# A change to a kernel

A Trainium2 kernel in raw Bass for eight cores. Each change is traced through the code before it is run; then its result is given, and at the end why.

## The inputs

The reference program's inputs, by name, type and shape, before any split over the cores:

~~~text
dense_ctx: float32 [512, 16]
ids: int32 [512, 64]
tbl_0: float32 [12500, 16]
tbl_1: float32 [1000, 16]
tbl_2: float32 [1000, 16]
tbl_3: float32 [125000, 16]
tbl_4: float32 [12500, 16]
tbl_5: float32 [1250, 16]
tbl_6: float32 [12500, 16]
tbl_7: float32 [125000, 16]
tbl_8: float32 [1000, 16]
tbl_9: float32 [1250, 16]
tbl_10: float32 [125000, 16]
tbl_11: float32 [12500, 16]
tbl_12: float32 [1250, 16]
tbl_13: float32 [125000, 16]
tbl_14: float32 [1250, 16]
tbl_15: float32 [1000, 16]
tbl_16: float32 [1250, 16]
tbl_17: float32 [1250, 16]
tbl_18: float32 [12500, 16]
tbl_19: float32 [1000, 16]
tbl_20: float32 [12500, 16]
tbl_21: float32 [12500, 16]
tbl_22: float32 [12500, 16]
tbl_23: float32 [125000, 16]
tbl_24: float32 [1250, 16]
tbl_25: float32 [12500, 16]
tbl_26: float32 [125000, 16]
tbl_27: float32 [1000, 16]
tbl_28: float32 [1250, 16]
tbl_29: float32 [1000, 16]
tbl_30: float32 [125000, 16]
tbl_31: float32 [1250, 16]
tbl_32: float32 [125000, 16]
tbl_33: float32 [12500, 16]
tbl_34: float32 [125000, 16]
tbl_35: float32 [1000, 16]
tbl_36: float32 [1250, 16]
tbl_37: float32 [1000, 16]
tbl_38: float32 [12500, 16]
tbl_39: float32 [12500, 16]
tbl_40: float32 [1250, 16]
tbl_41: float32 [125000, 16]
tbl_42: float32 [125000, 16]
tbl_43: float32 [12500, 16]
tbl_44: float32 [1250, 16]
tbl_45: float32 [1000, 16]
tbl_46: float32 [12500, 16]
tbl_47: float32 [125000, 16]
tbl_48: float32 [12500, 16]
tbl_49: float32 [1000, 16]
tbl_50: float32 [125000, 16]
tbl_51: float32 [12500, 16]
tbl_52: float32 [12500, 16]
tbl_53: float32 [1000, 16]
tbl_54: float32 [12500, 16]
tbl_55: float32 [1250, 16]
tbl_56: float32 [1000, 16]
tbl_57: float32 [1000, 16]
tbl_58: float32 [1000, 16]
tbl_59: float32 [1250, 16]
tbl_60: float32 [12500, 16]
tbl_61: float32 [1250, 16]
tbl_62: float32 [1250, 16]
tbl_63: float32 [1000, 16]
W_top1: float32 [400, 512]
b_top1: float32 [512]
W_top2: float32 [512, 256]
b_top2: float32 [256]
W_top3: float32 [256, 1]
L0_rec_W0: float32 [4096, 128]
L0_rec_W1: float32 [8192, 128]
L0_rec_W2: float32 [8192, 128]
~~~

## The kernel

This version passes the check below.

~~~python
from contextlib import ExitStack
import numpy as np
import concourse.bass as bass
from concourse import mybir
ALU = mybir.AluOpType
ACT = mybir.ActivationFunctionType
AX = mybir.AxisListType
F32 = mybir.dt.float32
F32R = mybir.dt.float32r
I32 = mybir.dt.int32
CORES = 8
P = 128
B = 512
S = B // CORES
F = 64
D = 16
N = 128
TS = P // D
TILES = S // TS
H1, H2 = 512, 256
BLOCK = 32
GROUPS = [[0], [1], [2, 3], [4, 5], [6, 7]]
NG = len(GROUPS)
GROUP_OF = {t: g for g, tiles in enumerate(GROUPS) for t in tiles}
WIDE = max(len(tiles) for tiles in GROUPS) * P
WIDTH = [len(tiles) * P for tiles in GROUPS]
LOOKUPS = [len(tiles) * TS // 2 for tiles in GROUPS]
LOOKUP0 = [sum(LOOKUPS[:g]) for g in range(NG)]
TURN = 4
NT0 = BLOCK // 2 + 1
WARMUP = 7
TURN_LEAD = 2
TURNED = [1, 2, 3, 4, 8, 12, 16]
ZBUFS = 9
ZHBUFS = 4
SPLIT = [
    [],
    [],
    [16],
    [9, 10, 11, 12, 13, 14, 15, 16],
    [0, 2, 3, 6, 7, 8, 9, 10, 11, 12, 13, 14, 15, 16],
]
POOL_PRODUCTS = [[] for _ in GROUPS]
SPLITS = [(g, n) for g in range(NG) for n in SPLIT[g]]
SPLIT_INDEX = {gn: e for e, gn in enumerate(SPLITS)}
Z_INDEX = {}
for g in range(NG):
    for n in range(NT0):
        Z_INDEX[g, n] = sum((n in POOL_PRODUCTS[g]) == (m in POOL_PRODUCTS[h]) for h, m in Z_INDEX)
POOL_Z = [sum(len(POOL_PRODUCTS[h]) for h in range(g)) for g in range(NG + 1)]
DVE_Z = [g * NT0 - POOL_Z[g] for g in range(NG + 1)]
QUAD = 4
QUADS = F // QUAD
SLOTS = TILES * QUADS
YBANKS = 5
TMPS = 4
ROLES = [
    "DDFPPDPVPDPPDVPD",
    "FPDPPVPDPDPVPDPD",
    "FDPDPVPDPDPDPDPD",
    "FDPDPVPDPDPDPDPD",
    "FDPDPVPDPDPDPDPD",
    "FDPDPVPDPDPDPDPD",
    "FDPDPDPDPDPDPDDD",
    "FPPDPDPDPDVDVVDD",
]
ROLE = "".join(ROLES)
FIRST_D = [t * QUADS + ROLES[t].index("D") for t in range(TILES)]
ADD_LAG = 3
CHUNKS = 8
CH = F // CHUNKS
AHEAD = 3
WHOLE_QUADS = 11
EARLY = -1
HIGH_AT = [-1, -1, -1, -1, -1, 0, 7, 9]
LOW_AT = [-1, -1, 0, 3, 1, 6, 9, 11]
HIGH_ORDER = sorted(range(CHUNKS), key=lambda c: HIGH_AT[c])
LOW_ORDER = sorted(range(CHUNKS), key=lambda c: LOW_AT[c])
HIGH0_AFTER = 3
BASE1_AT = 0
PRODUCTS0_AFTER = 7
W0_SUM1_AFTER = 6
def spread(g, head, tail):
    first, last = GROUPS[g - 1][0] * QUADS + head, (GROUPS[g - 1][-1] + 1) * QUADS - tail
    return [first + j * (last - first) // (STEPS - 1) for j in range(STEPS)]
LO_LAG, L0_LAG = 2, 5
STEPS = NT0 + L0_LAG
HEAD = [None, 5, 1, 5, 0]
TAIL = [None, 5, 5, 5, 5]
STEP_SLOT = [None] + [spread(g, HEAD[g], TAIL[g]) for g in range(1, NG)]
POOL_LEAD = 2
POOL_PRODUCTS_AT = {}
for g in range(1, NG):
    for n in POOL_PRODUCTS[g]:
        POOL_PRODUCTS_AT.setdefault(STEP_SLOT[g][n] - POOL_LEAD, []).append((g, n))
W0_HI_SLOT, W0_LO_SLOT = 22, 25
HALVES = 5
HALVES_SLOT = [None] + [GROUPS[g][0] * QUADS - HALVES for g in range(1, NG)]
XT_AT = [None, 4, 1, 5, 0]
XT_SLOT = [None] + [GROUPS[g - 1][0] * QUADS + XT_AT[g] for g in range(1, NG)]
FOLD_SLOTS = [7, 8, 9, 10]
H1_SLOT = 11
G_SLOT = 13
BD_SLOT = 12
SH = S // 2
LIN1_BEFORE = 1
H1_BEFORE = 0
L2_FROM = 126
L2_STEP = 5
COLS = P // SH
LOOKUP_FROM = {2: 0, 3: 12, 4: 30}
LOOKUP_SLOT = {}
for g in LOOKUP_FROM:
    for k in range(LOOKUPS[g]):
        LOOKUP_SLOT.setdefault(LOOKUP_FROM[g] + k, []).append((g, k))
EARLY_LOOKUPS = [(g, k) for g in range(NG) if g not in LOOKUP_FROM for k in range(LOOKUPS[g])]
def acc_ops():
    ops = [(k, 0, k) for k in range(SLOTS) if ROLE[k] == "D"]
    ops += [(v_slot(k), 1, k) for k in range(SLOTS) if ROLE[k] == "V"]
    return [k for _, _, k in sorted(ops)]
def v_slot(k):
    return min(k + ADD_LAG, (k // QUADS + 1) * QUADS - 1)
ACC_INDEX = {k: e for e, k in enumerate(acc_ops())}
ACT_QUADS = [k for k in range(SLOTS) if ROLE[k] != "D"]
ACT_INDEX = {k: e for e, k in enumerate(ACT_QUADS)}
SECOND = [t * QUADS + ROLES[t].index("P") for t in range(TILES)]
POOL_QUADS = [k for k in range(SLOTS) if ROLE[k] == "P" and k not in SECOND]
CHAIN = {k: sum(m // QUADS == k // QUADS and m < k for m in POOL_QUADS) % 2 for k in POOL_QUADS}
CHAIN_INDEX = {k: sum(m < k and CHAIN[m] == CHAIN[k] for m in POOL_QUADS) for k in POOL_QUADS}
TMP_QUADS = [k for k in range(SLOTS) if ROLE[k] in "PV" and k not in SECOND]
TMP_INDEX = {k: e for e, k in enumerate(TMP_QUADS)}
CHUNKS_AT = {}
for c in range(CHUNKS):
    CHUNKS_AT.setdefault(min(k for k in range(WHOLE_QUADS, 2 * QUADS) if k % QUADS * QUAD // CH == c), []).append(c)
L2_FIELDS = {s: range(min(F, (s - L2_FROM) * L2_STEP), min(F, (s - L2_FROM + 1) * L2_STEP)) for s in range(L2_FROM, SLOTS)}
L2_LATE = range(min(F, max(0, SLOTS - L2_FROM) * L2_STEP), F)
W2_SLOT, W2_STEP = 34, 3
def accs_by(t):
    return sum(k < t * QUADS for k in ACC_INDEX)
def adds_by(t, chain):
    return sum(k < t * QUADS and CHAIN[k] == chain for k in POOL_QUADS)
def acts_by(t):
    return sum(k < t * QUADS for k in ACT_QUADS)
def tower(nc, tables, ids, mask, mask2, eye, eye2, eye4, w0a, w0b, w1, w2, dense, wt1, wt1d, bt1, wt2, bt2, wt3, y):
    with ExitStack() as ctx:
        def sb(name, shape, dt=F32):
            return ctx.enter_context(nc.sbuf_tensor(name, shape, dt))
        def psum(name, shape):
            return ctx.enter_context(nc.psum_tensor(name, shape, F32))
        def sem(name):
            return ctx.enter_context(nc.semaphore(name))
        ids_sb = sb("ids_sb", [P, S // 2 + 1], I32)
        idx = sb("idx", [P, S // 2], I32)
        raw = sb("raw", [P, S // 2, D])
        ident = sb("ident", [P, P])
        ident2 = sb("ident2", [P, S])
        ident4 = sb("ident4", [P, SH])
        ones = sb("ones", [1, S])
        mask_sb = sb("mask_sb", [P, TS])
        half_mask = sb("half_mask", [P, TS // 2])
        xa = sb("xa", [P, 2, WIDE])
        xb = sb("xb", [P, 2, WIDE])
        xa_turned = sb("xa_turned", [P, TURN - 1, WIDE])
        xb_turned = sb("xb_turned", [P, TURN, WIDE])
        w0 = sb("w0", [P, NT0, N])
        w0_hi = sb("w0_hi", [P, NT0, N], F32R)
        w0_lo = sb("w0_lo", [P, NT0, N], F32R)
        w1_hi = sb("w1_hi", [P, F * N], F32R)
        w1_lo = sb("w1_lo", [P, F * N], F32R)
        w2_sb = sb("w2_sb", [P, F, N])
        gbuf = sb("gbuf", [P, F, S])
        z = sb("z", [P, ZBUFS, WIDE])
        z_hi = sb("z_hi", [P, ZHBUFS, WIDE], F32R)
        z_lo = sb("z_lo", [P, ZHBUFS, WIDE], F32R)
        h0_hi = sb("h0_hi", [P, 2, WIDE], F32R)
        h0_lo = sb("h0_lo", [P, 2, WIDE], F32R)
        xs = sb("xs", [P, TILES, F])
        xs_hi = sb("xs_hi", [P, TILES, F], F32R)
        xs_lo = sb("xs_lo", [P, TILES, F], F32R)
        bd_hi = sb("bd_hi", [P, 2, TS // 2, F], F32R)
        bd_lo = sb("bd_lo", [P, 2, TS // 2, F], F32R)
        acc_d = sb("acc_d", [P, 2, QUAD * N])
        acc_p = sb("acc_p", [P, 2, 2, QUAD * N])
        tmp = sb("tmp", [P, TMPS, QUAD * N])
        h1 = sb("h1", [P, 2, N])
        h1_hi = sb("h1_hi", [P, 2, N], F32R)
        h1_lo = sb("h1_lo", [P, 2, N], F32R)
        h0sum = sb("h0sum", [P, S])
        h1sum = sb("h1sum", [P, S])
        h0_whole = sb("h0_whole", [P, P])
        h2sum = sb("h2sum", [P, S])
        dense_t = sb("dense_t", [D, S])
        bt1_sb = sb("bt1_sb", [P, H1 // P])
        y_half = sb("y_half", [P, 1])
        y_sb = sb("y_sb", [1, S])
        yq = psum("yq", [P, YBANKS, QUAD * N])
        l0bank = psum("l0bank", [P, 512])
        gx = psum("gx", [P, 512])
        small = psum("small", [P, 512])
        ids_in = sem("ids_in")
        idx_ready = sem("idx_ready")
        lookups_issued = sem("lookups_issued")
        warmup_ready = sem("warmup_ready")
        ones_ready = sem("ones_ready")
        looked_up = [sem(f"looked_up{g}") for g in range(NG)]
        consts_in = sem("consts_in")
        w0_in = [sem("w0_in0"), sem("w0_in1")]
        w0_sum0, w0_sum1 = sem("w0_sum0"), sem("w0_sum1")
        w0_hi_ready = sem("w0_hi_ready")
        w0_lo_ready = sem("w0_lo_ready")
        w1_in = [sem(f"w1_in{c}") for c in range(CHUNKS)]
        w1_hi_ready = sem("w1_hi_ready")
        w1_lo_ready = sem("w1_lo_ready")
        w2_in = sem("w2_in")
        top_in = sem("top_in")
        base_act = sem("base_act")
        base1_act = sem("base1_act")
        base_dve = sem("base_dve")
        base_in = [None, None] + [sem(f"base_in{g}") for g in range(2, NG)]
        turned = sem("turned")
        z_ready = sem("z_ready")
        z_pool = sem("z_pool")
        z_used = sem("z_used")
        z_hi_ready = sem("z_hi_ready")
        z_lo_ready = sem("z_lo_ready")
        h0_whole_ready = sem("h0_whole_ready")
        h0_hi_ready = sem("h0_hi_ready")
        h0_lo_ready = sem("h0_lo_ready")
        h0_summed = sem("h0_summed")
        xt_ready = sem("xt_ready")
        xs_ready = sem("xs_ready")
        xs_hi_ready = sem("xs_hi_ready")
        xs_lo_ready = sem("xs_lo_ready")
        h1_hi_ready = sem("h1_hi_ready")
        h1_lo_ready = sem("h1_lo_ready")
        y_ready = sem("y_ready")
        act_quad = sem("act_quad")
        acc_half = sem("acc_half")
        pool_add = [sem("pool_add0"), sem("pool_add1")]
        fold = sem("fold")
        bd_ready = sem("bd_ready")
        g_ready = sem("g_ready")
        g_taken = sem("g_taken")
        l2_ready = sem("l2_ready")
        h2part_ready = sem("h2part_ready")
        h2turned = sem("h2turned")
        h2sum_ready = sem("h2sum_ready")
        lin1 = sem("lin1")
        hid1_act = sem("hid1_act")
        hid1_dve = sem("hid1_dve")
        lin2 = sem("lin2")
        y_half_ready = sem("y_half_ready")
        lin3 = sem("lin3")
        y_in_sbuf = sem("y_in_sbuf")
        y_out = sem("y_out")
        stage = [w2_sb[:, c * CH:(c + 1) * CH, :] for c in range(CHUNKS)]
        w0b_sb = gbuf[:].rearrange("p i s -> p (i s)")[:, 0:(NT0 - 2) * N].rearrange("p (t n) -> p t n", n=N)
        w0_flat, z_flat = w0[:].rearrange("p t n -> p (t n)"), z[:].rearrange("p b c -> p (b c)")
        wt1_sb = w0_flat[:, 0:3 * H1].rearrange("p (k f) -> p k f", f=H1)
        wt1d_sb = w0_flat[0:D, 3 * H1:4 * H1]
        wt2_sb, wt3_sb, hid1, hid2, h2part = (
            z_flat[:, a:b].rearrange("p (k f) -> p k f", f=f) for a, b, f in
            ((0, 1024, H2), (1024, 1152, P), (1152, 1408, S), (1408, 1536, P), (1536, 1792, N)))
        wt3_sb, hid2 = wt3_sb[:, 0, :], hid2[:, 0, :]
        bt2_sb = z_flat[0:1, 1792:1792 + H2]
        W0_PARTS = [(1, 6), (6, NT0 - 1)]
        l0acc, xt = l0bank[:, 0:WIDE], l0bank[:, WIDE:]
        g_halves = [gx[:, 0:TS // 2 * F], small[:, 512 - TS // 2 * F:]]
        l2_out = [l0bank[:, 0:N], gx[:, 0:N]]
        h2_out, lin2_out, y_out_bank = yq[:, YBANKS - 1, 0:S], small[:, 0:P], gx[0:1, 0:S]
        top_loads = [(wt1_sb, wt1), (wt1d_sb, wt1d), (wt2_sb, wt2), (bt1_sb[:], bt1), (bt2_sb, bt2),
                     (wt3_sb[0:S, :], wt3[0:1, :].to_broadcast([S, P])), (wt3_sb[S:P, :], wt3[1:2, :].to_broadcast([S, P])),
                     (dense_t[:], dense), (ident2[:], eye2), (ident4[:], eye4)]
        TOP_LOADED = 16 * len(top_loads)
        block = ctx.enter_context(nc.Block())
        def raw_cols(g, rows):
            k = LOOKUP0[g]
            return raw[rows, k:k + LOOKUPS[g], :].rearrange("p k d -> p (k d)")
        def base_pieces(g):
            half, buf = WIDTH[g] // 2, g % 2
            pieces = []
            for h in range(2):
                cols, r0 = slice(h * half, (h + 1) * half), h * F
                pieces += [(xa[0:F, buf, cols], raw_cols(g, slice(r0, r0 + F))),
                           (xb[0:F, buf, cols], raw_cols(g, slice(r0, r0 + F))),
                           (xa[F:P, buf, cols], raw_cols(g, slice(r0, r0 + F))),
                           (xb[F:F + BLOCK, buf, cols], raw_cols(g, slice(r0 + BLOCK, r0 + F))),
                           (xb[F + BLOCK:P, buf, cols], raw_cols(g, slice(r0, r0 + BLOCK)))]
            return pieces
        def wait_product(engine, g, n):
            if n in POOL_PRODUCTS[g]:
                engine.wait_ge(z_pool, Z_INDEX[g, n] + 1)
            else:
                engine.wait_ge(z_ready, Z_INDEX[g, n] + 1)
        def make_product(engine, nc_engine, g, n, done):
            a, b = (0, TURN) if n == NT0 - 1 else (n // TURN, n % TURN)
            cols, zi = slice(0, WIDTH[g]), g * NT0 + n
            if n > 0 or g > 0:
                engine.wait_ge(turned, g * len(TURNED) + sum(m <= n for m in TURNED))
            if zi >= ZBUFS:
                engine.wait_ge(z_used, zi - ZBUFS + 1)
            in_a = xa_turned[:, a - 1, cols] if a else xa[:, g % 2, cols]
            in_b = xb_turned[:, b - 1, cols] if b else xb[:, g % 2, cols]
            nc_engine.tensor_tensor(z[:, zi % ZBUFS, cols], in_a, in_b, ALU.mult).then_inc(done, 1)
        def wait_base(engine, g):
            if g == 0:
                engine.wait_ge(base_act, 5)
                engine.wait_ge(base_dve, 5)
            elif g == 1:
                engine.wait_ge(base1_act, 10)
            else:
                engine.wait_ge(base_in[g], 16 * 10)
        def every_other_pair(ap, odd):
            return ap.rearrange("p (a b m) n -> p a b (m n)", b=2, m=2)[:, :, odd, :]
        def quads(sl):
            return sl.rearrange("p (m n) -> p m n", n=N)
        @block.sync
        def _(sp):
            sp.dma_start(ids_sb[:], ids).then_inc(ids_in, 16)
            for part, (a, b) in enumerate(W0_PARTS):
                first, last = (0 if part == 0 else a), (b if part == 0 else NT0)
                sp.dma_start(w0[:, first:last, :], w0a[:, first:last, :]).then_inc(w0_in[part], 16)
                sp.dma_start(w0b_sb[:, a - 1:b - 1, :], w0b[:, a - 1:b - 1, :]).then_inc(w0_in[part], 16)
            sp.dma_start(ident[:], eye).then_inc(consts_in, 16)
            sp.dma_start(mask_sb[:], mask).then_inc(consts_in, 16)
            sp.dma_start(half_mask[:], mask2).then_inc(consts_in, 16)
            sp.wait_ge(lookups_issued, 1)
            for c in range(CHUNKS):
                if c >= AHEAD:
                    sp.wait_ge(w1_in[c - AHEAD], 16)
                sp.dma_start(stage[c], w1[:, c * CH:(c + 1) * CH, :]).then_inc(w1_in[c], 16)
            def bring_base(g):
                sp.wait_ge(looked_up[g], 16 * LOOKUPS[g])
                sp.wait_ge(z_ready, DVE_Z[g - 1])
                if POOL_Z[g - 1] > 0:
                    sp.wait_ge(z_pool, POOL_Z[g - 1])
                sp.wait_ge(xt_ready, g - 1)
                for out, in_ in base_pieces(g):
                    sp.dma_start(out, in_).then_inc(base_in[g], 16)
            bring_base(2)
            sp.wait_ge(y_ready, WHOLE_QUADS)
            sp.wait_ge(w1_hi_ready, CHUNKS)
            sp.wait_ge(w1_lo_ready, len(LOW_ORDER))
            bring_base(3)
            for e, c in enumerate(range(0, F, CH)):
                sp.wait_ge(y_ready, W2_SLOT + e * W2_STEP)
                for odd in range(2):
                    sp.dma_start(every_other_pair(w2_sb[:, c:c + CH, :], odd), every_other_pair(w2[:, c:c + CH, :], odd)).then_inc(w2_in, 16)
            bring_base(4)
            sp.wait_ge(z_used, NG * NT0)
            for out, in_ in top_loads:
                sp.dma_start(out, in_).then_inc(top_in, 16)
            sp.wait_ge(y_in_sbuf, 1)
            sp.dma_start(y, y_sb[:]).then_inc(y_out, 16)
            sp.wait_ge(y_out, 16)
        @block.gpsimd
        def _(pool):
            def lookup(g, k):
                col = LOOKUP0[g] + k
                nc.gpsimd.indirect_dma_start(out=raw[:, col, :], out_offset=None, in_=tables,
                                             in_offset=bass.IndirectOffsetOnAxis(ap=idx[:, col:col + 1], axis=0)
                                             ).then_inc(looked_up[g], 16)
            def block_diagonal(t):
                g = GROUP_OF[t]
                pool.wait_ge(xs_ready, g + 1)
                pool.wait_ge(xs_hi_ready, g + 1)
                if t == GROUPS[g][0]:
                    tiles = slice(t, t + len(GROUPS[g]))
                    nc.gpsimd.tensor_tensor(xs_lo[:, tiles, :], xs[:, tiles, :], xs_hi[:, tiles, :].bitcast(F32),
                                            ALU.subtract).then_inc(xs_lo_ready, 1)
                if t >= 2:
                    pool.wait_ge(g_ready, t - 1)
                pool.wait_ge(xs_lo_ready, g + 1)
                for out, in_ in ((bd_hi, xs_hi), (bd_lo, xs_lo)):
                    nc.gpsimd.tensor_tensor(out[:, t % 2], in_[:, t:t + 1, :].bitcast(F32).to_broadcast([P, TS // 2, F]),
                                            half_mask[:].unsqueeze(2).to_broadcast([P, TS // 2, F]), ALU.mult).then_inc(bd_ready, 1)
            def add(k):
                t = k // QUADS
                chain = CHAIN[k]
                pool.wait_ge(act_quad, ACT_INDEX[k] + 1)
                if CHAIN_INDEX[k] > 0:
                    pool.wait_ge(pool_add[chain], 16 * CHAIN_INDEX[k])
                nc.gpsimd.dma_start(acc_p[:, t % 2, chain, :], tmp[:, TMP_INDEX[k] % TMPS, :], accum_op=ALU.add
                                    ).then_inc(pool_add[chain], 16)
            def w0_sum_second():
                a, b = W0_PARTS[1]
                pool.wait_ge(w0_in[1], 32)
                nc.gpsimd.tensor_tensor(w0[:, a:b, :], w0[:, a:b, :], w0b_sb[:, a - 1:b - 1, :], ALU.add).then_inc(w0_sum1, 1)
            pool.wait_ge(ids_in, 16)
            nc.gpsimd.tensor_tensor(idx[:], ids_sb[:, 0:S // 2], ids_sb[:, S // 2:].to_broadcast([P, S // 2]), ALU.add).then_inc(idx_ready, 1)
            pool.wait_ge(idx_ready, 1)
            for n, (g, k) in enumerate(EARLY_LOOKUPS):
                if n == LOOKUPS[0]:
                    nc.gpsimd.memset(y_sb[:], 0.0).then_inc(lookups_issued, 1)
                if n == W0_SUM1_AFTER:
                    w0_sum_second()
                if n == PRODUCTS0_AFTER:
                    for m in POOL_PRODUCTS[0]:
                        if m == POOL_PRODUCTS[0][0]:
                            wait_base(pool, 0)
                        make_product(pool, nc.gpsimd, 0, m, z_pool)
                lookup(g, k)
            pool.wait_ge(consts_in, 16 * 3)
            for s in range(SLOTS):
                if s % QUADS == BD_SLOT:
                    block_diagonal(s // QUADS)
                for g, n in POOL_PRODUCTS_AT.get(s, ()):
                    if n == POOL_PRODUCTS[g][0]:
                        wait_base(pool, g)
                    make_product(pool, nc.gpsimd, g, n, z_pool)
                for g, k in LOOKUP_SLOT.get(s, ()):
                    lookup(g, k)
                if s in CHAIN:
                    add(s)
            for g in range(NG):
                pool.wait_ge(looked_up[g], 16 * LOOKUPS[g])
        @block.scalar
        def _(act):
            def copy(out, in_, done):
                nc.scalar.activation(out, in_, ACT.Copy).then_inc(done, 1)
            def w1_high(c):
                act.wait_ge(w1_in[c], 16)
                copy(w1_hi[:, c * CH * N:(c + 1) * CH * N], stage[c].rearrange("p i n -> p (i n)"), w1_hi_ready)
            def high(g):
                act.wait_ge(z_used, (g + 1) * NT0)
                if g >= 2:
                    act.wait_ge(y_ready, (GROUPS[g - 2][-1] + 1) * QUADS)
                copy(h0_hi[:, g % 2, 0:WIDTH[g]], l0acc[:, 0:WIDTH[g]], h0_hi_ready)
            def x_out(g):
                act.wait_ge(xt_ready, g + 1)
                n = len(GROUPS[g])
                tiles, x = slice(GROUPS[g][0], GROUPS[g][0] + n), xt[:, 0:n * F].rearrange("p (t i) -> p t i", i=F)
                copy(xs[:, tiles, :], x, xs_ready)
                act.wait_ge(xs_ready, g + 1)
                copy(xs_hi[:, tiles, :], xs[:, tiles, :], xs_hi_ready)
            def z_high(g, n):
                i = SPLIT_INDEX[g, n]
                wait_product(act, g, n)
                if i >= ZHBUFS:
                    act.wait_ge(z_used, SPLITS[i - ZHBUFS][0] * NT0 + SPLITS[i - ZHBUFS][1] + 1)
                copy(z_hi[:, i % ZHBUFS, 0:WIDTH[g]], z[:, (g * NT0 + n) % ZBUFS, 0:WIDTH[g]], z_hi_ready)
            def scale(k):
                t, q = k // QUADS, k % QUADS
                if ROLE[k] == "F" or k == SECOND[t]:
                    act.wait_ge(xs_ready, GROUP_OF[t] + 1)
                    if t >= 2:
                        act.wait_ge(fold, 4 * (t - 2) + 2)
                    out = acc_p[:, t % 2, 0 if ROLE[k] == "F" else 1, :]
                else:
                    m = TMP_INDEX[k]
                    if m >= TMPS:
                        before = TMP_QUADS[m - TMPS]
                        if ROLE[before] == "P":
                            act.wait_ge(pool_add[CHAIN[before]], 16 * (CHAIN_INDEX[before] + 1))
                        else:
                            act.wait_ge(acc_half, 2 * ACC_INDEX[before] + 2)
                    out = tmp[:, m % TMPS, :]
                act.wait_ge(y_ready, k + 1)
                for m in range(QUAD):
                    i = q * QUAD + m
                    ins = nc.scalar.activation(out[:, m * N:(m + 1) * N], yq[:, k % YBANKS, m * N:(m + 1) * N], ACT.Copy,
                                               scale=xs[:, t, i:i + 1])
                ins.then_inc(act_quad, 1)
            def g_out(t):
                act.wait_ge(g_ready, t + 1)
                for half in range(2):
                    s0 = t * TS + half * TS // 2
                    copy(gbuf[:, :, s0:s0 + TS // 2].rearrange("p i s -> p s i"), g_halves[half].rearrange("p (s i) -> p s i", i=F),
                         g_taken)
            def h1_high(t):
                act.wait_ge(fold, 4 * t + 4)
                if t >= 2:
                    act.wait_ge(g_ready, t - 1)
                copy(h1_hi[:, t % 2, :], h1[:, t % 2, :], h1_hi_ready)
            act.wait_ge(looked_up[0], 16 * LOOKUPS[0])
            for out, in_ in base_pieces(0)[1::2]:
                copy(out, in_, base_act)
            x_out(0)
            for e, c in enumerate(HIGH_ORDER):
                if e == HIGH0_AFTER:
                    act.wait_ge(z_used, NT0)
                    copy(h0_whole[:], l0acc[:, 0:P], h0_whole_ready)
                    high(0)
                if HIGH_AT[c] == EARLY:
                    w1_high(c)
            for s in range(SLOTS):
                t, q = s // QUADS, s % QUADS
                for c in HIGH_ORDER:
                    if HIGH_AT[c] == s:
                        w1_high(c)
                if s == BASE1_AT:
                    act.wait_ge(looked_up[1], 16 * LOOKUPS[1])
                    for out, in_ in base_pieces(1):
                        copy(out, in_, base1_act)
                if s == W0_HI_SLOT:
                    act.wait_ge(w0_sum0, 1)
                    act.wait_ge(w0_sum1, 1)
                    copy(w0_hi[:], w0[:], w0_hi_ready)
                if ROLE[s] != "D":
                    scale(s)
                if t >= 1 and q == H1_SLOT:
                    h1_high(t - 1)
                if t >= 1 and q == G_SLOT + 1:
                    g_out(t - 1)
                for g in range(1, NG):
                    if s == XT_SLOT[g]:
                        x_out(g)
                    for j in range(STEPS):
                        if s == STEP_SLOT[g][j] and j in SPLIT[g]:
                            z_high(g, j)
                    if s == HALVES_SLOT[g]:
                        high(g)
            h1_high(TILES - 1)
            act.wait_ge(l2_ready, 1)
            copy(h2part[:, 0, :], l2_out[0], h2part_ready)
            act.wait_ge(g_ready, TILES)
            copy(h1sum[:], small[:, 0:S], h2sum_ready)
            g_out(TILES - 1)
            act.wait_ge(l2_ready, 2)
            copy(h2part[:, 1, :], l2_out[1], h2part_ready)
            act.wait_ge(top_in, TOP_LOADED)
            for m in range(0, H1 // P, 2):
                act.wait_ge(lin1, m + 1)
                nc.scalar.activation(hid1[:, m, :], yq[:, m, 0:S], ACT.Relu, bias=bt1_sb[:, m:m + 1]).then_inc(hid1_act, 1)
        @block.vector
        def _(dve):
            def w0_sum_first():
                a, b = W0_PARTS[0]
                dve.wait_ge(w0_in[0], 32)
                nc.vector.tensor_tensor(w0[:, a:b, :], w0[:, a:b, :], w0b_sb[:, a - 1:b - 1, :], ALU.add).then_inc(w0_sum0, 1)
            def w1_low(c):
                cols = slice(c * CH * N, (c + 1) * CH * N)
                dve.wait_ge(w1_hi_ready, HIGH_ORDER.index(c) + 1)
                nc.vector.tensor_tensor(w1_lo[:, cols], stage[c].rearrange("p i n -> p (i n)"), w1_hi[:, cols].bitcast(F32),
                                        ALU.subtract).then_inc(w1_lo_ready, 1)
            def turn(g, n):
                cols = slice(0, WIDTH[g])
                if n < TURN:
                    out, in_, by = xb_turned[:, n - 1, cols], xb[:, g % 2, cols], n
                elif n == NT0 - 1:
                    out, in_, by = xb_turned[:, TURN - 1, cols], xb[:, g % 2, cols], n
                else:
                    out, in_, by = xa_turned[:, n // TURN - 1, cols], xa[:, g % 2, cols], -n
                nc.vector.stream_shuffle(out, in_, [(u + by) % BLOCK for u in range(BLOCK)]).then_inc(turned, 1)
            def product(g, n):
                if n == 0:
                    wait_base(dve, g)
                    if g >= 1 and POOL_Z[g] > 0:
                        dve.wait_ge(z_pool, POOL_Z[g])
                    for first in range(1, TURN_LEAD):
                        turn(g, first)
                if n not in POOL_PRODUCTS[g]:
                    make_product(dve, nc.vector, g, n, z_ready)
                if n + TURN_LEAD in TURNED:
                    turn(g, n + TURN_LEAD)
            def z_low(g, n):
                i, cols = SPLIT_INDEX[g, n], slice(0, WIDTH[g])
                dve.wait_ge(z_hi_ready, i + 1)
                nc.vector.tensor_tensor(z_lo[:, i % ZHBUFS, cols], z[:, (g * NT0 + n) % ZBUFS, cols],
                                        z_hi[:, i % ZHBUFS, cols].bitcast(F32), ALU.subtract).then_inc(z_lo_ready, 1)
            def low(g):
                cols = slice(0, WIDTH[g])
                dve.wait_ge(h0_hi_ready, g + 1)
                nc.vector.tensor_tensor(h0_lo[:, g % 2, cols], l0acc[:, cols], h0_hi[:, g % 2, cols].bitcast(F32),
                                        ALU.subtract).then_inc(h0_lo_ready, 1)
                first = GROUPS[g][0] * TS
                nc.vector.tensor_reduce(h0sum[:, first:first + WIDTH[g] // D], l0acc[:, cols].rearrange("p (s d) -> p s d", d=D),
                                        AX.X, ALU.add).then_inc(h0_summed, 1)
            def h1_low(t):
                dve.wait_ge(h1_hi_ready, t + 1)
                nc.vector.tensor_tensor(h1_lo[:, t % 2, :], h1[:, t % 2, :], h1_hi[:, t % 2, :].bitcast(F32),
                                        ALU.subtract).then_inc(h1_lo_ready, 1)
            def accumulate(k):
                t, q = k // QUADS, k % QUADS
                e, acc = ACC_INDEX[k], acc_d[:, t % 2, :]
                dve.wait_ge(y_ready, k + 1)
                if k == FIRST_D[t]:
                    dve.wait_ge(xs_ready, GROUP_OF[t] + 1)
                    if t >= 2:
                        dve.wait_ge(fold, 4 * (t - 1))
                    nc.vector.tensor_tensor(quads(acc), quads(yq[:, k % YBANKS, :]),
                                            xs[:, t, q * QUAD:(q + 1) * QUAD].unsqueeze(2).to_broadcast([P, QUAD, N]),
                                            ALU.mult).then_inc(acc_half, 2)
                    return
                for m in range(QUAD):
                    i, cols = q * QUAD + m, slice(m * N, (m + 1) * N)
                    if m % 2 == 0:
                        dve.wait_ge(acc_half, 2 * e - 1 + m // 2)
                    ins = nc.vector.scalar_tensor_tensor(out=acc[:, cols], in0=yq[:, k % YBANKS, cols], scalar=xs[:, t, i:i + 1],
                                                         in1=acc[:, cols], op0=ALU.mult, op1=ALU.add)
                    if m % 2 == 1:
                        ins.then_inc(acc_half, 1)
            def add(k):
                e, acc = ACC_INDEX[k], acc_d[:, (k // QUADS) % 2, :]
                dve.wait_ge(act_quad, ACT_INDEX[k] + 1)
                dve.wait_ge(acc_half, 2 * e)
                nc.vector.tensor_tensor(acc, acc, tmp[:, TMP_INDEX[k] % TMPS, :], ALU.add).then_inc(acc_half, 2)
            def fold_step(t, step):
                acc = acc_d[:, t % 2, :]
                if step < 2:
                    if step == 0:
                        dve.wait_ge(acc_half, 2 * accs_by(t + 1))
                        dve.wait_ge(act_quad, acts_by(t + 1))
                    else:
                        dve.wait_ge(fold, 4 * t + 1)
                    dve.wait_ge(pool_add[step], 16 * adds_by(t + 1, step))
                    nc.vector.tensor_tensor(acc, acc, acc_p[:, t % 2, step, :], ALU.add).then_inc(fold, 1)
                elif step == 2:
                    dve.wait_ge(fold, 4 * t + 2)
                    nc.vector.tensor_tensor(acc[:, 0:2 * N], acc[:, 0:2 * N], acc[:, 2 * N:4 * N], ALU.add).then_inc(fold, 1)
                else:
                    dve.wait_ge(fold, 4 * t + 3)
                    if t >= 2:
                        dve.wait_ge(g_ready, t - 1)
                    nc.vector.tensor_tensor(h1[:, t % 2, :], acc[:, 0:N], acc[:, N:2 * N], ALU.add).then_inc(fold, 1)
            nc.vector.memset(acc_d[:, 0, :], 0.0).then_inc(warmup_ready, 1)
            nc.vector.memset(ones[:], 1.0).then_inc(ones_ready, 1)
            w0_sum_first()
            dve.wait_ge(looked_up[0], 16 * LOOKUPS[0])
            for out, in_ in base_pieces(0)[0::2]:
                nc.vector.tensor_copy(out, in_).then_inc(base_dve, 1)
            for n in range(NT0):
                product(0, n)
            for c in LOW_ORDER:
                if LOW_AT[c] == EARLY:
                    w1_low(c)
            low(0)
            for s in range(SLOTS):
                t, q = s // QUADS, s % QUADS
                for c in LOW_ORDER:
                    if LOW_AT[c] == s:
                        w1_low(c)
                if s == W0_LO_SLOT:
                    dve.wait_ge(w0_hi_ready, 1)
                    nc.vector.tensor_tensor(w0_lo[:], w0[:], w0_hi[:].bitcast(F32), ALU.subtract).then_inc(w0_lo_ready, 1)
                if ROLE[s] == "D":
                    accumulate(s)
                for k in range(t * QUADS, s + 1):
                    if ROLE[k] == "V" and v_slot(k) == s:
                        add(k)
                if t >= 1 and q in FOLD_SLOTS:
                    fold_step(t - 1, FOLD_SLOTS.index(q))
                if t >= 1 and q == H1_SLOT + 1:
                    h1_low(t - 1)
                for g in range(1, NG):
                    for j in range(STEPS):
                        if s == STEP_SLOT[g][j] and j < NT0:
                            product(g, j)
                        if s == STEP_SLOT[g][j] and j - LO_LAG in SPLIT[g]:
                            z_low(g, j - LO_LAG)
                    if s == HALVES_SLOT[g]:
                        low(g)
            for step in range(4):
                fold_step(TILES - 1, step)
            h1_low(TILES - 1)
            dve.wait_ge(h2turned, 1)
            nc.vector.tensor_copy(h2sum[:], h2_out).then_inc(h2sum_ready, 1)
            dve.wait_ge(top_in, TOP_LOADED)
            for m in range(1, H1 // P, 2):
                dve.wait_ge(lin1, m + 1)
                nc.vector.tensor_scalar(hid1[:, m, :], yq[:, m, 0:S], bt1_sb[:, m:m + 1], 0.0, ALU.add, ALU.max).then_inc(hid1_dve, 1)
            dve.wait_ge(lin2, 1)
            nc.vector.scalar_tensor_tensor(out=hid2, in0=lin2_out, scalar=0.0, in1=wt3_sb, op0=ALU.max, op1=ALU.mult,
                                           accum_out=y_half[:]).then_inc(y_half_ready, 1)
            dve.wait_ge(lin3, 1)
            nc.vector.tensor_copy(y_sb[:], y_out_bank).then_inc(y_in_sbuf, 1)
        @block.tensor
        def _(pe):
            def turn_x(g):
                if g == 1:
                    pe.wait_ge(base1_act, 10)
                elif g > 1:
                    pe.wait_ge(base_in[g], 16 * 10)
                if g > 0:
                    pe.wait_ge(h0_lo_ready, g)
                    pe.wait_ge(h0_summed, g)
                for j in range(len(GROUPS[g])):
                    ins = nc.tensor.transpose(xt[:, j * F:(j + 1) * F], xa[0:F, g % 2, j * P:(j + 1) * P], ident[0:F, 0:F])
                ins.then_inc(xt_ready, 1)
            def contract(g, n):
                zi, out = g * NT0 + n, l0acc[:, 0:WIDTH[g]]
                if n == 0:
                    pe.wait_ge(xs_ready, g + 1)
                first, last = n == 0, n == NT0 - 1
                if n in SPLIT[g]:
                    i = SPLIT_INDEX[g, n]
                    pe.wait_ge(z_lo_ready, i + 1)
                    if i == 0:
                        pe.wait_ge(w0_lo_ready, 1)
                    hi, lo = z_hi[:, i % ZHBUFS, 0:WIDTH[g]], z_lo[:, i % ZHBUFS, 0:WIDTH[g]]
                    nc.tensor.matmul(out, w0_hi[:, n, :], hi, start=first, stop=False)
                    nc.tensor.matmul(out, w0_lo[:, n, :], hi, start=False, stop=False)
                    nc.tensor.matmul(out, w0_hi[:, n, :], lo, start=False, stop=last).then_inc(z_used, 1)
                else:
                    wait_product(pe, g, n)
                    nc.tensor.matmul(out, w0[:, n, :], z[:, zi % ZBUFS, 0:WIDTH[g]], start=first, stop=last).then_inc(z_used, 1)
            def bank_free(k):
                if ROLE[k] == "D":
                    pe.wait_ge(acc_half, 2 * ACC_INDEX[k] + 2)
                else:
                    pe.wait_ge(act_quad, ACT_INDEX[k] + 1)
            def l2_free():
                pe.wait_ge(h0_summed, NG)
                pe.wait_ge(xs_ready, NG)
                pe.wait_ge(w2_in, 32 * CHUNKS)
                pe.wait_ge(g_taken, TILES)
            def quad(k):
                t, q = k // QUADS, k % QUADS
                g = GROUP_OF[t]
                if k < WHOLE_QUADS:
                    pe.wait_ge(h0_whole_ready, 1)
                    pe.wait_ge(w1_in[q * QUAD // CH], 16)
                if k == WHOLE_QUADS or q == 0 and g > 0 and t == GROUPS[g][0]:
                    pe.wait_ge(h0_lo_ready, g + 1)
                for c in CHUNKS_AT.get(k, ()):
                    pe.wait_ge(w1_lo_ready, LOW_ORDER.index(c) + 1)
                if k >= YBANKS:
                    bank_free(k - YBANKS)
                col = (t - GROUPS[g][0]) * P
                lhs, rhs = slice(col, col + P), slice(q * QUAD * N, (q + 1) * QUAD * N)
                bank = yq[:, k % YBANKS, :]
                if k < WHOLE_QUADS:
                    c, i = q * QUAD // CH, q * QUAD % CH
                    nc.tensor.matmul(bank, h0_whole[:], stage[c][:, i:i + QUAD, :].rearrange("p i n -> p (i n)"),
                                     start=True, stop=True).then_inc(y_ready, 1)
                    return
                nc.tensor.matmul(bank, h0_hi[:, g % 2, lhs], w1_hi[:, rhs], start=True, stop=False)
                nc.tensor.matmul(bank, h0_hi[:, g % 2, lhs], w1_lo[:, rhs], start=False, stop=False)
                nc.tensor.matmul(bank, h0_lo[:, g % 2, lhs], w1_hi[:, rhs], start=False, stop=True).then_inc(y_ready, 1)
            def layer2(half, i):
                rows = slice(i % COLS * SH, (i % COLS + 1) * SH)
                ins = nc.tensor.matmul(l2_out[half][rows, :], gbuf[:, i, half * SH:(half + 1) * SH], w2_sb[:, i, :],
                                       start=(i < COLS), stop=(i >= F - COLS))
                if i == F - 1:
                    ins.then_inc(l2_ready, 1)
            def h2_turn(half):
                pe.wait_ge(h2part_ready, half + 1)
                ins = nc.tensor.matmul(h2_out[:, half * SH:(half + 1) * SH], h2part[:, half, :], ident4[:], start=True, stop=True)
                if half == 1:
                    ins.then_inc(h2turned, 1)
            def lin1_h1(m):
                nc.tensor.matmul(yq[:, m, 0:S], wt1_sb[:, 1, m * P:(m + 1) * P], h1sum[:], start=False, stop=False)
            def g_product(t):
                pe.wait_ge(h1_lo_ready, t + 1)
                pe.wait_ge(bd_ready, 2 * (t + 1))
                if t >= 1:
                    pe.wait_ge(g_taken, 2 * t)
                terms = ((h1_hi, bd_hi), (h1_hi, bd_lo), (h1_lo, bd_hi))
                for e, (left, right) in enumerate(terms):
                    for half in range(2):
                        rows = slice(half * P // 2, (half + 1) * P // 2)
                        nc.tensor.matmul(g_halves[half], left[rows, t % 2, :], right[rows, t % 2].rearrange("p s i -> p (s i)"),
                                         start=(e == 0), stop=(e == len(terms) - 1))
                nc.tensor.matmul(small[:, t * TS:(t + 1) * TS], h1[:, t % 2, :], mask_sb[:], start=True, stop=True).then_inc(g_ready, 1)
            pe.wait_ge(warmup_ready, 1)
            for _ in range(WARMUP):
                nc.tensor.matmul(yq[:, 0, :], acc_d[:, 0, 0:P], acc_d[:, 0, :], start=True, stop=True)
            pe.wait_ge(consts_in, 16 * 3)
            pe.wait_ge(base_act, 5)
            pe.wait_ge(base_dve, 5)
            turn_x(0)
            pe.wait_ge(w0_sum0, 1)
            for n in range(NT0):
                if n == W0_PARTS[1][0]:
                    pe.wait_ge(w0_sum1, 1)
                contract(0, n)
            for s in range(SLOTS):
                t, q = s // QUADS, s % QUADS
                quad(s)
                if t >= 1 and q == G_SLOT:
                    g_product(t - 1)
                for g in range(1, NG):
                    if s == XT_SLOT[g]:
                        turn_x(g)
                    for j in range(L0_LAG, STEPS):
                        if s == STEP_SLOT[g][j]:
                            contract(g, j - L0_LAG)
                for i in L2_FIELDS.get(s, ()):
                    if i == 0:
                        l2_free()
                    layer2(0, i)
            if len(L2_LATE) == F:
                l2_free()
            for i in L2_LATE:
                layer2(0, i)
            pe.wait_ge(top_in, TOP_LOADED)
            pe.wait_ge(h0_summed, NG)
            all_m = range(H1 // P)
            for m in all_m:
                if m == LIN1_BEFORE:
                    g_product(TILES - 1)
                bank_free(SLOTS - 1 - (SLOTS - 1 - m) % YBANKS)
                cols = slice(m * P, (m + 1) * P)
                nc.tensor.matmul(yq[:, m, 0:S], wt1_sb[:, 0, cols], h0sum[:], start=True, stop=False)
                nc.tensor.matmul(yq[:, m, 0:S], wt1d_sb[:, cols], dense_t[:], start=False, stop=False)
            pe.wait_ge(h2sum_ready, 1)
            h2_bank = YBANKS - 1
            bank_free(SLOTS - 1 - (SLOTS - 1 - h2_bank) % YBANKS)
            h2_turn(0)
            for m in range(H1_BEFORE):
                lin1_h1(m)
            pe.wait_ge(g_taken, 2 * TILES)
            for i in range(F):
                layer2(1, i)
            pe.wait_ge(ones_ready, 1)
            for half in range(H2 // P):
                nc.tensor.matmul(lin2_out[half * S:(half + 1) * S, :], ones[:], bt2_sb[:, half * P:(half + 1) * P],
                                 start=True, stop=False)
            for m in range(H1_BEFORE, H1 // P):
                lin1_h1(m)
            h2_turn(1)
            pe.wait_ge(h2sum_ready, 2)
            for m in all_m:
                nc.tensor.matmul(yq[:, m, 0:S], wt1_sb[:, 2, m * P:(m + 1) * P], h2sum[:], start=False, stop=True).then_inc(lin1, 1)
            for n in all_m:
                if n % 2 == 0:
                    pe.wait_ge(hid1_act, n // 2 + 1)
                else:
                    pe.wait_ge(hid1_dve, n // 2 + 1)
                for half in range(H2 // P):
                    ins = nc.tensor.matmul(lin2_out[half * S:(half + 1) * S, :], hid1[:, n, :], wt2_sb[:, n, half * P:(half + 1) * P],
                                           start=False, stop=(n == H1 // P - 1))
            ins.then_inc(lin2, 1)
            pe.wait_ge(y_half_ready, 1)
            nc.tensor.matmul(y_out_bank, y_half[:], ident2[:], start=True, stop=True).then_inc(lin3, 1)
def kernel(**inputs):
    import concourse.bacc as _bacc
    from concourse.bass_utils import run_bass_kernel_spmd as _run
    a = {name: np.ascontiguousarray(x) for name, x in inputs.items()}
    tables = np.concatenate([a[f"tbl_{f}"] for f in range(F)], axis=0)
    starts = np.cumsum([0] + [a[f"tbl_{f}"].shape[0] for f in range(F - 1)]).astype(np.int32)
    id_base = np.concatenate([starts, starts]).reshape(P, 1)
    part, tile = np.arange(P)[:, None], np.arange(NT0)[None, :]
    quadrant, row = part // BLOCK, part % BLOCK
    by_a = np.where(tile == NT0 - 1, 0, tile // TURN * TURN)
    by_b = np.where(tile == NT0 - 1, NT0 - 1, tile % TURN)
    first = BLOCK * np.array([0, 1, 0, 1])[quadrant] + (row - by_a) % BLOCK
    second = BLOCK * np.array([0, 1, 1, 0])[quadrant] + (row + by_b) % BLOCK
    w0 = a["L0_rec_W0"]
    def by_rows(w, rows):
        return np.ascontiguousarray(w.reshape(-1, rows, w.shape[-1]).transpose(1, 0, 2))
    mask = (np.arange(P)[:, None] // D == np.arange(TS)).astype(np.float32)
    shared = {
        "tables": tables, "mask": mask, "mask2": np.concatenate([mask[0:F, 0:TS // 2]] * 2, axis=0), "eye": np.eye(P, dtype=np.float32),
        "eye2": np.concatenate([np.eye(S, dtype=np.float32)] * 2, axis=0),
        "eye4": np.concatenate([np.eye(SH, dtype=np.float32)] * COLS, axis=0),
        "w0a": w0[first * F + second], "w0b": w0[(second * F + first)[:, 1:NT0 - 1]],
        "w1": by_rows(a["L0_rec_W1"], N), "w2": by_rows(a["L0_rec_W2"], N),
        "wt1": by_rows(a["W_top1"][0:3 * N], P), "wt1d": a["W_top1"][3 * N:],
        "bt1": np.ascontiguousarray(a["b_top1"].reshape(-1, P).T), "wt2": by_rows(a["W_top2"], P),
        "bt2": a["b_top2"].reshape(1, H2), "wt3": a["W_top3"].reshape(-1, P),
    }
    order = ["tables", "ids", "mask", "mask2", "eye", "eye2", "eye4", "w0a", "w0b", "w1", "w2", "dense", "wt1", "wt1d", "bt1", "wt2",
             "bt2", "wt3"]
    maps = []
    for core in range(CORES):
        rows = slice(core * S, (core + 1) * S)
        ids, lookups, s0 = a["ids"][rows], [], 0
        for tiles in GROUPS:
            half = len(tiles) * TS // 2
            lookups.append(np.concatenate([ids[s0:s0 + half].T, ids[s0 + half:s0 + 2 * half].T], axis=0))
            s0 += 2 * half
        own = {"ids": np.ascontiguousarray(np.concatenate(lookups + [id_base], axis=1)), "dense": np.ascontiguousarray(a["dense_ctx"][rows].T)}
        maps.append({f"{n}_dram": (own | shared)[n] for n in order})
    nc = _bacc.Bacc("TRN2", target_bir_lowering=False, num_devices=CORES)
    args = [nc.dram_tensor(n, x.shape, mybir.dt.from_np(x.dtype), kind="ExternalInput").ap() for n, x in maps[0].items()]
    args.append(nc.dram_tensor("y_dram", (1, S), F32, kind="ExternalOutput").ap())
    tower(nc, *args)
    r = _run(nc, maps, core_ids=list(range(CORES)))
    return np.concatenate([r.results[core]["y_dram"].reshape(S, 1) for core in range(CORES)], axis=0)
~~~

## The check

Each version is built for the chip and then run in the instruction-level simulator with its race detector on. The run must end, and the outputs must be finite and agree with the reference within bounds. A version can fail by a data race, a semaphore race, a deadlock, NaN or inf, wrong values, a read of memory that it has not written, or a refusal by the build. The simulator fills memory that was never written with NaN and refuses most reads of bytes that still belong to an earlier tile.

## Change 1, to the kernel above

~~~diff
--- before.py
+++ after.py
@@ -103,8 +103,8 @@
 G_SLOT = 13
 BD_SLOT = 12
 SH = S // 2
-LIN1_BEFORE = 1
-H1_BEFORE = 0
+LIN1_BEFORE = 2
+EARLY_FOLD = SLOTS - 2
 L2_FROM = 126
 L2_STEP = 5
 COLS = P // SH
@@ -119,7 +119,8 @@
     ops += [(v_slot(k), 1, k) for k in range(SLOTS) if ROLE[k] == "V"]
     return [k for _, _, k in sorted(ops)]
 def v_slot(k):
-    return min(k + ADD_LAG, (k // QUADS + 1) * QUADS - 1)
+    t = k // QUADS
+    return min(k + (ADD_LAG if t < TILES - 1 else 1), (t + 1) * QUADS - 1)
 ACC_INDEX = {k: e for e, k in enumerate(acc_ops())}
 ACT_QUADS = [k for k in range(SLOTS) if ROLE[k] != "D"]
 ACT_INDEX = {k: e for e, k in enumerate(ACT_QUADS)}
@@ -241,6 +242,7 @@
         bd_ready = sem("bd_ready")
         g_ready = sem("g_ready")
         g_taken = sem("g_taken")
+        g_taken_last = sem("g_taken_last")
         l2_ready = sem("l2_ready")
         h2part_ready = sem("h2part_ready")
         h2turned = sem("h2turned")
@@ -463,7 +465,7 @@
                 ins.then_inc(act_quad, 1)
             def g_out(t):
                 act.wait_ge(g_ready, t + 1)
-                for half in range(2):
+                for half in range(2 if t < TILES - 1 else 1):
                     s0 = t * TS + half * TS // 2
                     copy(gbuf[:, :, s0:s0 + TS // 2].rearrange("p i s -> p s i"), g_halves[half].rearrange("p (s i) -> p s i", i=F),
                          g_taken)
@@ -513,9 +515,9 @@
             h1_high(TILES - 1)
             act.wait_ge(l2_ready, 1)
             copy(h2part[:, 0, :], l2_out[0], h2part_ready)
-            act.wait_ge(g_ready, TILES)
+            g_out(TILES - 1)
+            act.wait_ge(g_taken_last, 1)
             copy(h1sum[:], small[:, 0:S], h2sum_ready)
-            g_out(TILES - 1)
             act.wait_ge(l2_ready, 2)
             copy(h2part[:, 1, :], l2_out[1], h2part_ready)
             act.wait_ge(top_in, TOP_LOADED)
@@ -574,6 +576,8 @@
                 t, q = k // QUADS, k % QUADS
                 e, acc = ACC_INDEX[k], acc_d[:, t % 2, :]
                 dve.wait_ge(y_ready, k + 1)
+                if k == SLOTS - 1:
+                    dve.wait_ge(fold, 4 * t + 1)
                 if k == FIRST_D[t]:
                     dve.wait_ge(xs_ready, GROUP_OF[t] + 1)
                     if t >= 2:
@@ -598,11 +602,14 @@
             def fold_step(t, step):
                 acc = acc_d[:, t % 2, :]
                 if step < 2:
+                    last = t == TILES - 1
                     if step == 0:
-                        dve.wait_ge(acc_half, 2 * accs_by(t + 1))
+                        dve.wait_ge(acc_half, 2 * (accs_by(t + 1) - last))
                         dve.wait_ge(act_quad, acts_by(t + 1))
                     else:
                         dve.wait_ge(fold, 4 * t + 1)
+                        if last:
+                            dve.wait_ge(acc_half, 2 * accs_by(t + 1))
                     dve.wait_ge(pool_add[step], 16 * adds_by(t + 1, step))
                     nc.vector.tensor_tensor(acc, acc, acc_p[:, t % 2, step, :], ALU.add).then_inc(fold, 1)
                 elif step == 2:
@@ -640,6 +647,8 @@
                         add(k)
                 if t >= 1 and q in FOLD_SLOTS:
                     fold_step(t - 1, FOLD_SLOTS.index(q))
+                if s == EARLY_FOLD:
+                    fold_step(TILES - 1, 0)
                 if t >= 1 and q == H1_SLOT + 1:
                     h1_low(t - 1)
                 for g in range(1, NG):
@@ -650,9 +659,13 @@
                             z_low(g, j - LO_LAG)
                     if s == HALVES_SLOT[g]:
                         low(g)
-            for step in range(4):
+            for step in range(1, 4):
                 fold_step(TILES - 1, step)
             h1_low(TILES - 1)
+            dve.wait_ge(g_ready, TILES)
+            s0 = S - TS // 2
+            nc.vector.tensor_copy(gbuf[:, :, s0:S].rearrange("p i s -> p s i"), g_halves[1].rearrange("p (s i) -> p s i", i=F)
+                                  ).then_inc(g_taken_last, 1)
             dve.wait_ge(h2turned, 1)
             nc.vector.tensor_copy(h2sum[:], h2_out).then_inc(h2sum_ready, 1)
             dve.wait_ge(top_in, TOP_LOADED)
@@ -741,12 +754,14 @@
             def lin1_h1(m):
                 nc.tensor.matmul(yq[:, m, 0:S], wt1_sb[:, 1, m * P:(m + 1) * P], h1sum[:], start=False, stop=False)
             def g_product(t):
-                pe.wait_ge(h1_lo_ready, t + 1)
+                pe.wait_ge(h1_hi_ready, t + 1)
                 pe.wait_ge(bd_ready, 2 * (t + 1))
                 if t >= 1:
                     pe.wait_ge(g_taken, 2 * t)
                 terms = ((h1_hi, bd_hi), (h1_hi, bd_lo), (h1_lo, bd_hi))
                 for e, (left, right) in enumerate(terms):
+                    if left is h1_lo:
+                        pe.wait_ge(h1_lo_ready, t + 1)
                     for half in range(2):
                         rows = slice(half * P // 2, (half + 1) * P // 2)
                         nc.tensor.matmul(g_halves[half], left[rows, t % 2, :], right[rows, t % 2].rearrange("p s i -> p (s i)"),
@@ -783,31 +798,33 @@
                 l2_free()
             for i in L2_LATE:
                 layer2(0, i)
+            g_product(TILES - 1)
             pe.wait_ge(top_in, TOP_LOADED)
             pe.wait_ge(h0_summed, NG)
             all_m = range(H1 // P)
-            for m in all_m:
-                if m == LIN1_BEFORE:
-                    g_product(TILES - 1)
+            def lin1_first(m):
                 bank_free(SLOTS - 1 - (SLOTS - 1 - m) % YBANKS)
                 cols = slice(m * P, (m + 1) * P)
                 nc.tensor.matmul(yq[:, m, 0:S], wt1_sb[:, 0, cols], h0sum[:], start=True, stop=False)
                 nc.tensor.matmul(yq[:, m, 0:S], wt1d_sb[:, cols], dense_t[:], start=False, stop=False)
-            pe.wait_ge(h2sum_ready, 1)
-            h2_bank = YBANKS - 1
-            bank_free(SLOTS - 1 - (SLOTS - 1 - h2_bank) % YBANKS)
-            h2_turn(0)
-            for m in range(H1_BEFORE):
-                lin1_h1(m)
-            pe.wait_ge(g_taken, 2 * TILES)
+            for m in range(LIN1_BEFORE):
+                lin1_first(m)
+            pe.wait_ge(g_taken, 2 * TILES - 1)
+            pe.wait_ge(g_taken_last, 1)
             for i in range(F):
                 layer2(1, i)
+            for m in range(LIN1_BEFORE, H1 // P):
+                lin1_first(m)
             pe.wait_ge(ones_ready, 1)
             for half in range(H2 // P):
                 nc.tensor.matmul(lin2_out[half * S:(half + 1) * S, :], ones[:], bt2_sb[:, half * P:(half + 1) * P],
                                  start=True, stop=False)
-            for m in range(H1_BEFORE, H1 // P):
+            pe.wait_ge(h2sum_ready, 1)
+            for m in all_m:
                 lin1_h1(m)
+            h2_bank = YBANKS - 1
+            bank_free(SLOTS - 1 - (SLOTS - 1 - h2_bank) % YBANKS)
+            h2_turn(0)
             h2_turn(1)
             pe.wait_ge(h2sum_ready, 2)
             for m in all_m:
~~~

### Trace

1. The diff, in order:
   - `LIN1_BEFORE` becomes 2, `H1_BEFORE` goes, and `EARLY_FOLD = SLOTS - 2` = 126 is new.
   - `v_slot` uses lag 1 for tile 7, which changes `ACC_INDEX`.
   - New semaphore `g_taken_last`.
   - `g_out(7)` copies only half 0.
   - ACT tail: `g_out(TILES - 1)`, a wait on `g_taken_last`, then the `h1sum` copy out of bank `small`.
   - `accumulate(127)` waits on `fold`; `fold_step(7, 0)` runs at slot 126 with a lower `acc_half` count; step 1 waits for the full count.
   - DVE tail: folds 1 to 3, then a `tensor_copy` of `g_halves[1]` into `gbuf[:, :, 60:64]`.
   - `g_product` waits on `h1_hi_ready` first and on `h1_lo_ready` before the third term.
   - PE tail: `g_product(7)` first, `lin1_first` for m=0,1, layer 2, `lin1_first` for m=2,3, the bias matmuls into `lin2_out`, then the `h2sum_ready` wait, `lin1_h1`, `h2_turn`.

2. `v_slot`. `ROLES[7]` is "FPPDPDPDPDVDVVDD", with V at 10, 12, 13. These now land at 11, 13, 14. The sorted operations end with D11, V10, V12, D14, V13, D15. The DVE loop issues `accumulate(123)` then `add(122)`; at 125 `add(124)`; at 126 `accumulate(126)` then `add(125)`; at 127 `accumulate(127)`. The indices match the issue order, so `2 * e` in `add` counts the right operations.

3. Does the early fold see an unfinished accumulator? At slot 126 it waits for `2 * (accs_by(8) - 1)`, which is everything but slot 127, for all ACT quads (the last is 125), and for all chain-0 pool adds. Seven tiles of folds have left `fold` at 28 and this one makes 29. `accumulate(127)` waits for `4 * 7 + 1` = 29 before it reads or writes `acc`. Step 1 waits for `acc_half` at its full count. The three read-modify-writes of `acc_d[:, 1, :]` are therefore ordered by completion semaphores, as the Trainium skill's page on VectorE requires even on one engine.

4. Can the early fold block for ever? It needs `scale(125)`, hence `y_ready` 126, and quad 125 needs only bank 120 freed by ACT. The temporary for 122 reuses that of 114, 124 that of 116, 125 that of 118; all three are P quads released by pool adds at slots before. Quad 127 needs `bank_free(122)`, an ACT count. Nothing there depends on the fold.

5. `g_product(7)`. It waits for `h1_hi_ready` 8, `bd_ready` 16 and `g_taken` 14. `g_out(0..6)` gives 14. The final mask matmul reads `h1`, whose writer is fold step 3, and `h1_high(7)` waited for `fold` 32 before raising `h1_hi_ready`; the third term also waits for `h1_lo_ready`. `bd_lo` is covered by the second increment per tile. The operands are ready.

6. The split take-out. ACT waits for `g_ready` 8, reads `gx[:, 0:256]`, and raises `g_taken` to 15. DVE waits for `g_ready` 8 and reads `small[:, 256:512]`. These are different banks, so the two engines do not collide. The destinations are `gbuf` columns 56 to 59 and 60 to 63, disjoint. `gbuf` columns 32 to 63 are read by `layer2(1, i)` after `g_taken` `2 * TILES - 1` = 15 and `g_taken_last` 1. A VectorE copy from PSUM to SBUF in fp32 is legal.

7. Does ACT read `small` while DVE does? `act.wait_ge(g_taken_last, 1)` stands in front of `copy(h1sum[:], small[:, 0:S], h2sum_ready)`, so DVE has finished with the bank. PE writes only `yq` banks 0 and 1 and then `gx` around that point. Up to layer 2 nothing collides in `small`.

8. Who writes `small` after that? `lin2_out` is `small[:, 0:P]`, and the bias matmuls write
   `lin2_out[half * S:(half + 1) * S, :]` with `start=True`. Together the two halves cover all 128 partitions and columns 0 to 127, so they overwrite columns 0 to 63, exactly what the `h1sum` copy reads. Before the change, `pe.wait_ge(h2sum_ready, 1)` came ahead of them, and that count is raised only when the `h1sum` copy completes. After the change the order is `layer2(1, i)`, `lin1_first(2)`, `lin1_first(3)`, `ones_ready`, the bias matmuls, and only then `pe.wait_ge(h2sum_ready, 1)`.

9. Does another wait order the two? PE's waits after `g_product(7)` and in front of the bias matmuls are:
   - `g_taken` 15, raised by the ACT copy of `gx`, which precedes the `h1sum` copy;
   - `g_taken_last` 1, raised by DVE; it releases ACT's `h1sum` copy and PE at the same moment;
   - `bank_free` for slots 125, 126, 127 and 123, all slot-loop work;
   - `top_in`, `h0_summed` and `ones_ready`, none downstream of the copy.

   So no semaphore leads from the `h1sum` read to the bias write. The 64 layer-2 matmuls between them take time but are no ordering. The Trainium skill's PSUM page says an overlap of a TensorE write and a ScalarE read on the same bank and quadrant is a collision, and here even the bytes are the same. With an overtaken read, `h1sum` would hold the bias in place of the sum.

10. The rest, briefly. `h2sum_ready` reaches 1 only from ACT, since DVE's increment needs `h2turned`, which PE issues after the wait for 1. `h2_turn` writes `yq` bank 4 after `bank_free(124)`. `l2_ready` 1 precedes `g_product(7)`, so ACT's first `h2part` copy does not hold the tail, and DVE's new wait on `g_ready` has PE's product ahead of it. No cycle appears.

11. Weighing. The fold, the slot numbering and the split copy hold. The one fault is the displaced `h2sum_ready` wait: PE's bias write to `small[:, 0:128]` is unordered with ACT's `h1sum` read of `small[:, 0:64]`. A detector that goes by semaphore order should report it on any schedule, even when time happens to separate the two. The forecast is a data race on that PSUM bank.

Verdict before the run: it fails with a data race (chance of passing: 6 in 100).

### Result

The version failed with a data race.

~~~text
PsumBankConflict: PSUM bank conflict (core 0): PE WRITE(small) and the earlier Activation READ(small) both use PSUM bank 7, partitions 0-31, and nothing orders them: the earlier instruction is Activation instruction #380 and engine PE is only synchronized with Activation instructions through #379.
Prior Instruction I-1083 : ACT Activation wait:S[g_taken_last]>=1 out=[dt.float32@h1sum_set:[[64, 128], [1, 64]]] in=[dt.float32@small_set:[[512, 128], [1, 64]], 0, 1, 0] func=ActivationFunctionType.Copy  update:S[h2sum_ready]++1
Current Instruction I-2998 :  PE Matmult wait:S[ones_ready]>=1 out=[dt.float32@small_set:[[512, 64], [1, 128]]] in=[dt.float32@z_set+1792:[[2304, 1], [1, 128]], dt.float32@ones_set:[[64, 1], [1, 64]]] start_tensor_calc=True stop_tensor_calc=False tile_size=(32, 64) tile_position=(0, 0) 
~~~

## Trying a fix

Steps 8 and 9 found it. The current instruction is the bias matmul into `lin2_out`, waiting only on `ones_ready`; the prior one, Activation #380, is the `h1sum` copy out of `small` that raises `h2sum_ready`. PE is synchronized only through #379. The displaced `pe.wait_ge(h2sum_ready, 1)` must again precede the first bias matmul.

~~~diff
--- before.py
+++ after.py
@@ -816,9 +816,9 @@
             for m in range(LIN1_BEFORE, H1 // P):
                 lin1_first(m)
+            pe.wait_ge(h2sum_ready, 1)
             pe.wait_ge(ones_ready, 1)
             for half in range(H2 // P):
                 nc.tensor.matmul(lin2_out[half * S:(half + 1) * S, :], ones[:], bt2_sb[:, half * P:(half + 1) * P],
                                  start=True, stop=False)
-            pe.wait_ge(h2sum_ready, 1)
             for m in all_m:
                 lin1_h1(m)
~~~

The wait now stands before both bias matmuls, so ACT's read of `small` has completed before PE writes it, and `lin1_h1` still follows the same wait. No cycle arises: the copy needs `g_ready` 8 and `g_taken_last` 1, both reached before PE gets there. DVE's second increment of `h2sum_ready` still needs the later `h2_turn(1)`. The remaining risk is a fault in the early fold or reordered tail that the first report hid; their counts appear sound. Chance of passing: 92 in 100.

The patched version passed the check.

The run confirms that the patched order builds, ends and passes the check with the race detector on; the patched version was not run on a chip. The patch cures the fault by putting the existing wait back in front of the bank's overwrite, and `lin1_h1` stays behind it. It gives up only the freedom of the bias matmuls to go ahead of the `h1sum` copy. The early fold, the new lag and the split copy remain.

## Why change 1 failed

The deciding rule is in the Trainium skill's PSUM page: accesses by two engines to one bank and quadrant have to be kept apart by semaphores.

In the kernel before the change two waits protected the read. `pe.wait_ge(h2sum_ready, 1)` stood earlier, and `pe.wait_ge(g_taken, 2 * TILES)` needed `g_out(TILES - 1)`, which ACT issued after the copy.

On a chip an overlap would raise an error and give wrong data. The 64 layer-2 matmuls and the four matmuls of `lin1_first` in between make an overlap unlikely, though nothing forbids it; not run.

The trace in hindsight. Steps 8 and 9 decided it, and both hold: one found the overwrite, the other listed PE's waits. Recounted and right: `bank_free` slots 125, 126, 127, 123 and 124, `fold` 28 then 29, temporaries 114, 116 and 118, and `gbuf` columns 56 to 63. Step 8 names one of the two old protections; the old `g_taken` wait for 16 was the other. The run of the patched version named no second fault. It keeps the early fold, the new lag and the split copy unchanged, so what steps 2 to 7 say of them agrees with the simulator. Nothing rested on left-out lines.

To carry over. When a PE sequence is reordered and a semaphore wait moves down with the matmuls that consume its data, check whether that wait also guarded an access that now comes ahead of it, to bytes or to a PSUM bank and quadrant that the signalling engine may still be using. Here a count raised before the read, or by another engine, did not stand in for it.
